# A change to a kernel

A Trainium2 kernel in raw Bass. Each change is traced through the code before it is run; then its result is given, and at the end why.

## The inputs

The reference program's inputs, by name, type and shape:

~~~text
x: float32 [8, 1024, 128]
adj: int32 [8, 1024, 1024]
L0_gnn_W: float32 [256, 128]
L0_gnn_b: float32 [128]
L1_gnn_W: float32 [128, 128]
L1_gnn_a: float32 [256, 1]
L2_gnn_W_w: float32 [128, 128]
L2_gnn_W_b: float32 [128]
L2_gnn_Q_w: float32 [128, 128]
L2_gnn_Q_b: float32 [128]
L2_gnn_K_w: float32 [128, 128]
L2_gnn_K_b: float32 [128]
L3_gnn_W: float32 [128, 128]
L3_gnn_a: float32 [32]
~~~

## The kernel

This version passes the check below. Parts that the changes do not touch are left out, as marked.

~~~python
import concourse.bass as bass
from concourse import mybir
from contextlib import ExitStack
F32 = mybir.dt.float32
BF16 = mybir.dt.bfloat16
F16 = mybir.dt.float16
I32 = mybir.dt.int32
U32 = mybir.dt.uint32
ALU = mybir.AluOpType
ACT = mybir.ActivationFunctionType
AX = mybir.AxisListType
P = 128
# ... lines 13 to 20 left out
SLOPE = 0.2
MASKED = 1.0e9
STEEP = 1.0e20
class Own:
    def __init__(self):
        self.value = 0
# ... lines 27 to 33 stand in the diff
    HEADS = 8
    HD = C // HEADS
    GAT = [(1, C), (HEADS, HD)]
    WH = C + 2 * HEADS
    SCORE_SCALE = 1.0 / float(C) ** 0.5
    RING = 2
# ... lines 40 to 44 left out
    with ExitStack() as ctx:
        def sb(name, shape, dt=F32):
            return ctx.enter_context(nc.sbuf_tensor(name, shape, dt))
        def ps(name, shape, dt=F32):
            return ctx.enter_context(nc.psum_tensor(name, shape, dt))
        def sem(name):
            return ctx.enter_context(nc.semaphore(name))
# ... lines 52 to 55 left out
        wcat = [sb("wcat1", [P, C + 2]), sb("wcat3", [P, C + 2 * HEADS])]
# ... lines 57 to 63 stand in the diff
        identb = sb("identb", [P, P], BF16)
        ident_big = sb("ident_big", [P, P], BF16)
        ones = sb("ones", [P, P])
# ... lines 67 to 70 left out
        before = sb("before", [P, P], F16)
# ... lines 72 to 102 left out
        xres = sb("xres", [P, T, C])
        h = sb("h", [P, T, C])
        h_t = sb("h_t", [P, N])
# ... lines 106 to 111 left out
        mask_t = sb("mask_t", [P, T, N], BF16)
        pos = sb("pos", [P, 2, T, N], BF16)
# ... lines 114 to 116 left out
        v = [v_sb[:, 0:T * 2 * (C + 1)].rearrange("p (t h w) -> p t h w", t=T, h=1),
# ... lines 118 to 129 stand in the diff
        a3_prod = o1[:, 1, 0:C].rearrange("p (h f) -> p h f", h=HEADS)
        o1_tot = sb("o1_tot", [P, 2, C + 1])
        recip = sb("recip", [P, T, HEADS])
# ... lines 133 to 138 left out
        hp = pos_f[:, 7 * N:8 * N].rearrange("p (t c) -> p t c", t=T)
# ... lines 140 to 144 left out
        o2 = sb("o2", [P, 2, C])
        ps_e = ps("ps_e", [P, 4, 512])
        ps_a = ps("ps_a", [P, 2, 512])
        ps_m = ps("ps_m", [P, 512])
        ps_n = ps("ps_n", [P, 512])
        wide_e = [ps_e[:, 2 * i:2 * i + 2, :].rearrange("p b w -> p (b w)") for i in (0, 1)]
        wide_a = ps_a[:, :, :].rearrange("p b w -> p (b w)")
        tiles_a = wide_a.rearrange("p (t w) -> p t w", t=T)
        mask_ps = [ps_e[:, i, :].bitcast(BF16) for i in range(2)]
# ... lines 154 to 159 stand in the diff
        consts = sem("consts")
# ... lines 161 to 193 left out
        x1_ready = sem("x1_ready")
# ... lines 195 to 197 left out
        mask_t_ready = sem("mask_t_ready")
        moments = sem("moments")
        act_own = sem("act_own")
        rstd_ready = sem("rstd_ready")
        shift_ready = sem("shift_ready")
        h_ready = sem("h_ready")
# ... lines 204 to 210 stand in the diff
        exps_ready = sem("exps_ready")
# ... lines 212 to 215 left out
        src_spread = sem("src_spread")
        ramp_ready = sem("ramp_ready")
        pos_ready = sem("pos_ready")
# ... lines 219 to 223 left out
        hp_done = sem("hp_done")
        hp_ready = sem("hp_ready")
# ... lines 226 to 234 left out
        x3_ready = sem("x3_ready")
# ... lines 236 to 243 left out
        v_att = sem("v_att")
# ... lines 245 to 249 left out
        NORM_SHIFT = (5, 7)
# ... lines 251 to 256 stand in the diff
            loads = [(w0_sb[:, :, :], w0.rearrange("(k p) o -> p k o", p=P)),
                     (b0_sb[:, :], b0.rearrange("(a n) -> a n", a=1)),
# ... lines 259 to 265 stand in the diff
                     (wcat[1][:, 0:C], w3), (a3_sb[:, :], a3)]
# ... lines 267 to 425 left out
        def _(act):
            act.preload_act_table_set("natural_log_exp_and_others")
            def deviation(mv_, rstd_, f, at, mom, rr):
                half = slice(HALF * f, HALF * f + HALF)
                act.wait_ge(mom, at + f + 1)
                act.activation(rstd_[:, half], mv_[:, half, 1], ACT.Ln, bias=eps_sb[:, 0:1])\
                    .then_inc(act_own, own.one())
                act.wait_ge(act_own, own.value)
                act.activation(rstd_[:, half], rstd_[:, half], ACT.Exp, scale=-0.5).then_inc(rr, 1)
            def normalise(src, dst, rstd_, shift_, f, at, rr, sr, ready):
                act.wait_ge(rr, at + f + 1)
                act.wait_ge(sr, at + f + 1)
                for t in range(HALF * f, HALF * f + HALF):
                    act.activation(dst[:, t, :], src[:, t, :], ACT.Relu, bias=shift_[:, t:t + 1],
                                   scale=rstd_[:, t:t + 1]).then_inc(ready, 1)
# ... lines 441 to 455 left out
            def turn_chosen(nb):
                act.wait_ge(chosen_turned, nb + 1)
                act.wait_ge(over_spread, nb * 2)
                act.activation(chosen_t[:, :], chosen_ps, ACT.Copy).then_inc(chosen_t_ready, 1)
            def layer_deviation(b, layer, f):
                deviation(mv, rstd, f, b * 6 + 2 * layer, moments, rstd_ready)
            def layer_norm(b, layer, f):
                normalise(xres if layer else x1, h, rstd, shift, f, b * 6 + 2 * layer, rstd_ready, shift_ready,
# ... lines 464 to 477 stand in the diff
            def split(b, g, group, k):
# ... lines 479 to 483 left out
                act.activation(vp[g][:, :, hs, k, :], v[g][:, :, hs, :], ACT.Copy).then_inc(part_ready, 1)
# ... lines 485 to 490 stand in the diff
                    act.activation(pos[:, head % 2, j, :], wide_e[head % 2 if g else 1], ACT.Relu,
                                   bias=big_dst[:, j, head:head + 1], scale=STEEP).then_inc(ramp_ready, 1)
            def turn_mask(b, j):
                act.wait_ge(mask_turned, b * T + j + 1)
                act.activation(mask_t[:, j, :], mask_ps[j % 2], ACT.Identity, bias=ones[:, 0:1], scale=1.0 / FAR)\
                    .then_inc(mask_t_ready, 1)
            def attention(b, has_next, has_far):
                nonlocal own
                own = Own()
# ... lines 500 to 515 stand in the diff
                    act.wait_ge(out1_done, b * T + t + 1)
                    if t >= 2:
                        act.wait_ge(x2_ready, b * T + t - 1)
                    act.activation(o1[:, t % 2, :], ps_a[:, t % 2, 0:2 * (C + 1)], ACT.Copy)\
# ... lines 520 to 527 left out
                turn(b, 1, 0)
                layer_norm(b, 1, 1)
                turn(b, 1, 1)
                act.wait_ge(qk_done, b * 2 + 1)
                act.activation(q_t, wide_e[0], ACT.Identity, bias=cols[:, 3:4], scale=SLOPE * SCORE_SCALE)\
# ... lines 533 to 540 stand in the diff
                        act.activation(e_sb[(t - 1) % 2], e_sb[(t - 1) % 2], ACT.Exp, bias=neg_max[:, t - 1:t],
                                       accum_out=row_sum[:, t - 1:t]).then_inc(probs_ready, 1)
                    if t < T:
                        act.wait_ge(scores_done, b * T + t + 1)
                        if t >= 2:
# ... lines 546 to 551 stand in the diff
                            act.wait_ge(out2_done, b * T + t - 2)
                        act.activation(p_t[(t - 1) % 2], wide_a, ACT.Copy).then_inc(probs_t_ready, 1)
# ... lines 554 to 575 left out
                for head in range(1, HEADS):
                    ramps(b, 1, head, range(0 if head > 1 else 3, T))
                    if has_next and head in AGG_COPY:
                        next_turn(b + 1, AGG_COPY.index(head))
                    if has_next and head - 2 in AGG_LINEAR:
                        layer_deviation(b + 1, 0, AGG_LINEAR.index(head - 2))
# ... lines 582 to 590 stand in the diff
            act.wait_ge(consts, 11)
# ... lines 592 to 606 left out
            act.wait_ge(act_own, own.value)
            act.sem_clear(act_own)
# ... lines 609 to 613 left out
        def _(pe):
            def rows(t):
                return slice(t * P, t * P + P)
            def next_turn_features(nb, first):
                if not first:
                    pe.wait_ge(v_ready, (nb - 1) * GROUP_COUNT + 1)
                for f in range(2):
                    pe.wait_ge(h0_ready, nb * T + HALF * (f + 1))
# ... lines 622 to 645 left out
            def next_turn(nb, f):
                pe.wait_ge(agg_ready, nb * T + HALF * (f + 1))
                pe.wait_ge(rest_done, nb * 2 + f + 1)
                if f:
                    pe.wait_ge(x1_ready, nb * 2 + 1)
# ... lines 651 to 653 left out
            def next_linear(nb, f):
                pe.wait_ge(h0_t_ready, nb * 2 + 2)
                pe.wait_ge(agg_t_ready, nb * 2 + f + 1)
                for t in range(HALF):
                    o, tile = ps_n[:, rows(t)], rows(HALF * f + t)
                    pe.matmul(o, h0_t[:, tile], w0_sb[:, 0, :], start=True, stop=False)
# ... lines 660 to 672 stand in the diff
                                     start=True, stop=True)
                return last
# ... lines 675 to 690 stand in the diff
                if head >= 2:
                    pe.wait_ge(pos_ready, b * T * (1 + HEADS) + T * k - T)
                wide(wide_e[head % 2 if g else 1], src_bc[:, k, :], h_t).then_inc(src_spread, 1)
            def turn_mask(b, parity, j):
                if j >= 2:
                    pe.wait_ge(mask_t_ready, b * T + j - 1)
                for t in range(T):
                    if j == 0:
                        pe.wait_ge(nmask_ready, b * T + t + 1)
# ... lines 700 to 710 stand in the diff
                    next_turn_features(b + 1, False)
                    pe.wait_ge(mask_t_ready, b * T + T)
# ... lines 713 to 715 left out
                for t in range(T):
                    if t >= 2:
                        pe.wait_ge(o1_ready, b * T + t - 1)
                    for part in range(2):
                        o = ps_a[:, t % 2, part * W:part * W + W]
                        for n in range(3 * T):
                            j, k = n // 3, n % 3
                            if t == 0 and part == 0 and k == 0:
                                pe.wait_ge(pos_ready, b * T * (1 + HEADS) + j + 1)
                            last = pe.matmul(o, pos[:, part, j, rows(t)], vp[0][:, j, 0, k, part * W:part * W + W],
                                             start=(n == 0), stop=(n == 3 * T - 1))
# ... lines 727 to 743 stand in the diff
                        if t >= 2:
                            pe.wait_ge(masked_ready, b * T + t - 1)
                        for f in range(2):
                            o, c = wide_e[t % 2][:, f * 512:f * 512 + 512], slice(f * 512, f * 512 + 512)
# ... lines 748 to 753 stand in the diff
                        if u == 0:
                            pe.wait_ge(hp_ready, b + 1)
# ... lines 756 to 760 left out
                    if t >= 2:
                        u = t - 2
                        pe.wait_ge(probs_t_ready, b * T + u + 1)
                        if u >= 2:
                            pe.wait_ge(x3_ready, b * T + u - 1)
                        elif u == 0 and has_next:
                            pe.wait_ge(h0_t_ready, (b + 1) * 2 + 2)
                        for j in range(T):
# ... lines 769 to 777 stand in the diff
                pe.wait_ge(v_ready, b * GROUP_COUNT + 3)
                W = HD + 1
                for head in range(HEADS):
                    if head:
                        pe.wait_ge(head_ready, b * HEADS + head)
                    for t in range(T):
                        for j in range(T):
                            if t == 0:
                                pe.wait_ge(pos_ready, b * T * (1 + HEADS) + T * (1 + head) + j + 1)
# ... lines 787 to 801 left out
                    if has_next and head in AGG_OVER:
                        spread_over(b + 1, AGG_OVER.index(head))
                    if has_next and head in AGG_LINEAR:
# ... lines 805 to 815 stand in the diff
            pe.transpose(ps_e[:, 2, 0:C], ww_sb[:, :], ident[:, :]).then_inc(setup_pe, 1)
# ... lines 817 to 826 left out
            for f in range(2):
                if f == 0:
                    pe.wait_ge(h0_t_ready, 2)
                next_turn(0, f)
# ... lines 831 to 837 stand in the diff
                    attention(even + parity, parity, True, True)
# ... lines 839 to 841 left out
        def _(dve):
            def moments_of(src, st_, mv_, f, own_sem, own, mom):
                tiles = range(HALF * f, HALF * f + HALF)
                for t in tiles:
                    dve.bn_stats(st_[:, t, :], src[:, t, :]).then_inc(own_sem, own.one())
# ... lines 847 to 850 left out
            def shift_of(mv_, rstd_, shift_, f, at, rr, sr):
                half = slice(HALF * f, HALF * f + HALF)
                dve.wait_ge(rr, at + f + 1)
                dve.scalar_tensor_tensor(out=shift_[:, half], in0=mv_[:, half, 0], scalar=-1.0, in1=rstd_[:, half],
                                         op0=ALU.mult, op1=ALU.mult).then_inc(sr, 1)
            def layer_moments(b, layer, f):
                dve.wait_ge(x3_ready if layer == 2 else x2_ready, b * T + HALF * f + HALF)
                moments_of(xres, st, mv, f, v_att, ch, moments)
            def layer_shift(b, layer, f):
                shift_of(mv, rstd, shift, f, b * 6 + 2 * layer, rstd_ready, shift_ready)
# ... lines 861 to 963 left out
            def reduce(nb, own, t):
                dve.wait_ge(gather_done[t % RING], nb * GATHER_SIGNALS + 16 * FEW * (t // RING + 1))
                rows = gathered[:, t % RING, :]
                for n in (6, 3):
                    fold(rows[:, 0:n * C], rows[:, 0:n * C], rows[:, n * C:2 * n * C]).then_inc(v_next, own.one())
                    dve.wait_ge(v_next, own.value)
                fold(rows[:, 0:C], rows[:, 0:C], rows[:, C:2 * C]).then_inc(v_next, own.one())
# ... lines 971 to 973 left out
                fold(agg[:, t, :], rows[:, 0:C], rows[:, 2 * C:3 * C]).then_inc(agg_ready, 1)
            def reduce_over(nb, own):
                dve.wait_ge(over_done, (nb + 1) * 16 * OVER)
                rows = over_rows[:, :]
                for n in (6, 3):
                    fold(rows[:, 0:n * C], rows[:, 0:n * C], rows[:, n * C:2 * n * C]).then_inc(v_next, own.one())
                    dve.wait_ge(v_next, own.value)
                fold(rows[:, 0:C], rows[:, 0:C], rows[:, C:2 * C]).then_inc(v_next, own.one())
                dve.wait_ge(v_next, own.value)
                fold(over_max[:, :], rows[:, 0:C], rows[:, 2 * C:3 * C]).then_inc(over_max_ready, 1)
            def next_over(nb, f):
                dve.wait_ge(over_spread, nb * 2 + f + 1)
                half = agg_t[:, f * 512:f * 512 + 512]
                fold(half, half, ps_n[:, :]).then_inc(agg_t_ready, 1)
            def next_finish(nb, f):
                dve.wait_ge(linear_done, nb * 2 + f + 1)
                dve.wait_ge(residual_loaded, nb * 16 + 16)
                s = slice(HALF * f, HALF * f + HALF)
# ... lines 992 to 1018 stand in the diff
                count = hs.stop - hs.start
                dve.wait_ge(exps_ready, b * 2 + g + 1)
                for t0, t1, bank in wh_banks:
                    wh = bank[:, 0:(t1 - t0) * WH].rearrange("p (t w) -> p t w", w=WH)[:, :, hs.start * Fd:hs.stop * Fd]
# ... lines 1023 to 1033 left out
            def split(b, g, group):
# ... lines 1035 to 1038 left out
                dve.tensor_tensor(rest, rest, vp[g][:, :, hs, 0, :], ALU.subtract).then_inc(rest_ready, 1)
            def split_last(b, g, group):
                hs = GROUPS[g][group]
                dve.wait_ge(part_ready, (b * GROUP_COUNT + g + group) * 2 + 2)
# ... lines 1043 to 1060 stand in the diff
                if t == 0:
                    dve.wait_ge(stored, ZERO_ROWS + b * 16)
                o, tot = o1[:, t % 2, :], o1_tot[:, t % 2, :]
                dve.scalar_tensor_tensor(out=tot, in0=o[:, W:2 * W], scalar=beta[:, t, 0:1], in1=o[:, 0:W],
                                         op0=ALU.mult, op1=ALU.add).then_inc(v_att, ch.one())
                dve.wait_ge(v_att, ch.value)
                dve.reciprocal(recip[:, t, 0:1], tot[:, C:W]).then_inc(v_att, ch.one())
                dve.wait_ge(v_att, ch.value)
                dve.scalar_tensor_tensor(out=xres[:, t, :], in0=tot[:, 0:C], scalar=recip[:, t, 0:1],
                                         in1=x1[:, t, :], op0=ALU.mult, op1=ALU.add).then_inc(x2_ready, 1)
            def masked_max(b, t):
# ... lines 1072 to 1079 left out
                dve.tensor_scalar(neg_max[:, t:t + 1], row_max[:, t:t + 1], -1.0, None, ALU.mult)\
                    .then_inc(neg_max_ready, 1)
            def combine2(b, t):
# ... lines 1083 to 1093 stand in the diff
                dve.tensor_reduce(all_out[:, t, :, :],
                                          ps_m[:, 0:3 * HEADS * W].rearrange("p (h k w) -> p h w k", h=HEADS, k=3),
                                          AX.X, ALU.add).then_inc(all_ready, 1)
            def sum_head(b, head):
# ... lines 1098 to 1100 left out
                W = 2 * (HD + 1)
# ... lines 1102 to 1108 stand in the diff
                plus = head_out[:, :, :, 0:W].rearrange("p h t w -> p t h w")
                minus = head_out[:, :, :, W:2 * W].rearrange("p h t w -> p t h w")
                a = all_out[:, :, :, :]
# ... lines 1112 to 1117 stand in the diff
                dve.reciprocal(recip[:, :, :], a[:, :, :, HD]).then_inc(combined_ready, 1)
# ... lines 1119 to 1123 left out
            def first_moments(b, f, own):
                dve.wait_ge(x1_ready, b * 2 + f + 1)
                moments_of(x1, st, mv, f, v_next, own, moments)
            def attention(b, parity, has_next, has_far):
                nonlocal ch
                ch = Own()
                nxt = Own()
                parts = iter(SEARCH_PARTS)
                sums = iter(range(T))
                def run_search(n=1):
                    for _ in range(n if has_far else 0):
                        search(b + 2, parity, nxt, *next(parts))
# ... lines 1136 to 1183 stand in the diff
                    if t == 7:
                        layer_shift(b, 2, 0)
# ... lines 1186 to 1192 stand in the diff
                split(b, 1, 0)
# ... lines 1194 to 1203 left out
                for head in range(HEADS):
# ... lines 1205 to 1212 left out
                    if has_next and head - 1 in AGG_OVER:
                        next_over(b + 1, AGG_OVER.index(head - 1))
                    if has_next and head - 1 in AGG_LINEAR:
                        f = AGG_LINEAR.index(head - 1)
                        next_finish(b + 1, f)
# ... lines 1218 to 1228 stand in the diff
                    dve.wait_ge(v_next, nxt.value)
                    dve.sem_clear(v_next)
            ch = None
            dve.wait_ge(consts, 11)
            nxt0 = Own()
# ... lines 1234 to 1241 left out
            dve.tensor_copy(identb[:, :], ident[:, :]).then_inc(sv, 1)
            dve.tensor_scalar(ident_big[:, :], ident[:, :], MASKED / FAR, None, ALU.mult).then_inc(sv, 1)
            for k in range(2):
                dve.tensor_tensor(a3_prod, wcat[1][:, 0:C].rearrange("p (h f) -> p h f", h=HEADS),
                                  a3_sb[:, k * HD:(k + 1) * HD].unsqueeze(1).broadcast_to([P, HEADS, HD]),
                                  ALU.mult).then_inc(sv, 1)
# ... lines 1248 to 1252 left out
            dve.tensor_copy(wcat[0][:, C:C + 2], ps_e[:, 3, 0:2]).then_inc(sv, 1)
            dve.wait_ge(sv, 7)
            dve.tensor_copy(src_bc[:, 0, :], wcat[0][:, C:C + 1].broadcast_to([P, P]))
            dve.tensor_copy(src_bc[:, 1:1 + HEADS, :],
                            wcat[1][:, C:C + HEADS].unsqueeze(2).broadcast_to([P, HEADS, P])).then_inc(sv, 1)
# ... lines 1258 to 1261 left out
            dve.tensor_tensor(cols[:, 1:3], cols[:, 1:3], ps_e[:, 1, 2 * C:2 * C + 2], ALU.add).then_inc(sv, 1)
            dve.wait_ge(sv, 10)
            dve.tensor_scalar(cols[:, 3:4], cols[:, 1:2], SLOPE * SCORE_SCALE, None, ALU.mult).then_inc(sv, 1)
            dve.tensor_copy(identh[:, :], ident[:, :]).then_inc(sv, 1)
            for _ in range(HALF + 3):
                search(0, 0, nxt0, *next(parts0))
            for f in range(2):
                next_moments(1, f, nxt0)
                next_shift(1, f)
            choose(0, 0, nxt0)
# ... lines 1272 to 1290 stand in the diff
                for parity in range(2):
# ... lines 1292 to 1295 left out
def kernel(**inputs):
# ... lines 1297 to 1300 left out
    def arr(name):
        return np.asarray(inputs[name])
    laid = {
# ... lines 1304 to 1309 stand in the diff
    }
    nc = bacc.Bacc("TRN2", target_bir_lowering=False, num_devices=1)
    arrays, args = {}, []
    for name, a in laid.items():
        a = np.ascontiguousarray(a)
# ... lines 1315 to 1320 left out
~~~

## The check

Each version is built for the chip and then run in the instruction-level simulator with its race detector on. The run must end, and the outputs must be finite and agree with the reference within bounds. A version can fail by a data race, a semaphore race, a deadlock, NaN or inf, wrong values, a read of memory that it has not written, or a refusal by the build. The simulator fills memory that was never written with NaN and refuses most reads of bytes that still belong to an earlier tile.

## Change 1, to the kernel above

~~~diff
--- before.py
+++ after.py
@@ -27,7 +27,7 @@
     def one(self):
         self.value += 1
         return 1
-def graph_layers_kernel(nc, x, adj, w0, b0, w1, w1_t, a1, ww_t, wb, qw_t, qb, kw_t, kb, w3, a3, out):
+def graph_layers_kernel(nc, x, adj, w0, b0, w1, w1_t, a1, ww_t, wb, wb_b, qw_t, qb, kw_t, kb, w3, a3, out):
     B, N, C = x.shape
     T = N // P
     HALF = T // 2
@@ -57,7 +57,7 @@
         src_bc = sb("src_bc", [P, 1 + HEADS, P])
         ww_sb = sb("ww_sb", [P, C])
         qk_w = sb("qk_w", [P, 2, C])
-        wb_row = sb("wb_row", [1, C])
+        wb_bc = sb("wb_bc", [P, C])
         cols = sb("cols", [P, 4])
         a3_sb = sb("a3_sb", [P, 2 * HD])
         ident = sb("ident", [P, P])
@@ -118,12 +118,12 @@
              v_sb[:, :].rearrange("p (t h w) -> p t h w", t=T, h=HEADS)]
         vp = [vp_sb[:, 0:T * 6 * (C + 1)].rearrange("p (t h k w) -> p t h k w", t=T, h=1, k=3),
               vp_sb[:, :].rearrange("p (t h k w) -> p t h k w", t=T, h=HEADS, k=3)]
+        dst_top = sb("dst_top", [P, HEADS])
         dmax = sb("dmax", [HEADS, 1])
         dmax_diag = sb("dmax_diag", [HEADS, HEADS])
-        dmax_all = sb("dmax_all", [P, HEADS])
-        dist = sb("dist", [P, T, HEADS])
+        ends = sb("ends", [P, T, 2 * HEADS])
         big_dst = sb("big_dst", [P, T, HEADS])
-        reach = sb("reach", [P, T, HEADS])
+        neg_dst = sb("neg_dst", [P, T])
         beta = sb("beta", [P, T, HEADS])
         o1 = sb("o1", [P, 2, 2 * (C + 1)])
         ww_turned = o1[:, 0, 0:C]
@@ -154,6 +154,7 @@
         rank_ps = ps_e[:, 0, 0:T + 1]
         listed_ps = ps_e[:, 0, 32:32 + OVER]
         chosen_ps = ps_e[:, 1, :].bitcast(F16)
+        turn_banks = [(ps_n[:, :], ps_n[:, :]), (ps_n[:, :], ps_m[:, :]), (ps_a[:, 0, :], ps_a[:, 1, :])]
         wh_banks = [(0, 3, ps_a[:, 0, :]), (3, 6, ps_a[:, 1, :]), (6, 8, ps_m[:, :])]
         GATHER_SIGNALS = 16 * FEW * T // RING
         weights_in = sem("weights_in")
@@ -204,7 +205,9 @@
         h_turned = sem("h_turned")
         h_t_ready = sem("h_t_ready")
         wh_done = sem("wh_done")
-        dst_done = sem("dst_done")
+        dst_top_ready = sem("dst_top_ready")
+        dst_top_turned = sem("dst_top_turned")
+        big_ready = sem("big_ready")
         diag_ready = sem("diag_ready")
         dmax_spread = sem("dmax_spread")
         dist_ready = sem("dist_ready")
@@ -251,6 +254,8 @@
         PAIR_TOP = (4, 5, 6)
         GROUPS = [[slice(0, 1)], [slice(0, 2), slice(2, HEADS)]]
         GROUP_COUNT = 3
+        COMPARED = 3
+        RAMPS = T * (1 + HEADS) - COMPARED
         block = ctx.enter_context(nc.Block())
         @block.sync
         def _(sp):
@@ -259,7 +264,7 @@
                      (w1_sb[:, :], w1), (wcat[0][:, 0:C], w1_t),
                      (a1_sb[:, :], a1),
                      (ww_sb[:, :], ww_t), (qk_w[:, 0, :], qw_t), (qk_w[:, 1, :], kw_t),
-                     (wb_row[:, :], wb.rearrange("(a n) -> a n", a=1)),
+                     (wb_bc[:, :], wb_b),
                      (cols[:, 0:1], wb.rearrange("(p a) -> p a", a=1)),
                      (cols[:, 1:2], qb.rearrange("(p a) -> p a", a=1)),
                      (cols[:, 2:3], kb.rearrange("(p a) -> p a", a=1)),
@@ -464,14 +469,14 @@
                           h_ready)
             def turn(b, layer, f):
                 act.wait_ge(h_turned, b * 6 + 2 * layer + f + 1)
-                act.activation(h_t[:, f * 512:f * 512 + 512], ps_a[:, f, :] if layer == 2 else (ps_n, ps_m)[f][:, :],
-                               ACT.Copy).then_inc(h_t_ready, 1)
+                act.activation(h_t[:, f * 512:f * 512 + 512], turn_banks[layer][f], ACT.Copy).then_inc(h_t_ready, 1)
             def exps(b, g):
                 H, Fd = GAT[g]
                 act.wait_ge(dist_ready, b * 2 + g + 1)
-                act.activation(v[g][:, :, :, Fd], dist[:, :, 0:H], ACT.Exp)
-                act.activation(v[g][:, :, :, 2 * Fd + 1], dist[:, :, 0:H], ACT.Exp, scale=SLOPE)
-                act.activation(beta[:, :, 0:H], reach[:, :, 0:H], ACT.Relu).then_inc(act_own, own.one())
+                dist, reach = ends[:, :, H:2 * H], ends[:, :, 0:H]
+                act.activation(v[g][:, :, :, Fd], dist, ACT.Exp)
+                act.activation(v[g][:, :, :, 2 * Fd + 1], dist, ACT.Exp, scale=SLOPE)
+                act.activation(beta[:, :, 0:H], reach, ACT.Relu).then_inc(act_own, own.one())
                 act.wait_ge(act_own, own.value)
                 act.activation(beta[:, :, 0:H], beta[:, :, 0:H], ACT.Exp, scale=SLOPE - 1.0)\
                     .then_inc(exps_ready, 1)
@@ -485,6 +490,7 @@
             def ramps(b, g, head, js):
                 k = head if g == 0 else 1 + head
                 act.wait_ge(src_spread, b * (1 + HEADS) + k + 1)
+                act.wait_ge(big_ready, b * 2 + g + 1)
                 if g and head >= 2:
                     act.wait_ge(head_done, b * HEADS + head - 1)
                 for j in js:
@@ -500,16 +506,15 @@
                 for j in (0, 1):
                     turn_mask(b, j)
                 exps(b, 0)
-                ramps(b, 0, 0, (0, 1))
-                for j in (2,):
+                for j in (2, 3):
                     turn_mask(b, j)
                 split(b, 0, 0, 0)
-                for j in (3, 4):
+                for j in (4, 5):
                     turn_mask(b, j)
                 split(b, 0, 0, 1)
-                for j in (5, 6, 7):
+                for j in (6, 7):
                     turn_mask(b, j)
-                ramps(b, 0, 0, range(2, T))
+                ramps(b, 0, 0, range(COMPARED, T))
                 if has_next:
                     next_turn_features(b + 1)
                 for t in range(T):
@@ -533,8 +538,6 @@
                     .then_inc(qk_ready, 1)
                 act.wait_ge(qk_done, b * 2 + 2)
                 act.activation(k_t, wide_e[1], ACT.Identity, bias=cols[:, 2:3]).then_inc(qk_ready, 1)
-                act.wait_ge(hp_done, b + 1)
-                act.activation(hp, tiles_a, ACT.Copy).then_inc(hp_ready, 1)
                 for t in range(T + 1):
                     if t:
                         act.wait_ge(neg_max_ready, b * T + t)
@@ -546,6 +549,9 @@
                             act.wait_ge(masked_ready, b * T + t - 1)
                         act.activation(e_relu[t % 2], wide_e[t % 2], ACT.Relu, scale=(1.0 - SLOPE) / SLOPE)\
                             .then_inc(relu_ready, 1)
+                    if t == 0:
+                        act.wait_ge(hp_done, b + 1)
+                        act.activation(hp, tiles_a, ACT.Copy).then_inc(hp_ready, 1)
                     if t:
                         act.wait_ge(probs_turned, b * T + t)
                         if t > 2:
@@ -582,9 +588,9 @@
                     if has_next and head == HEADS - 2:
                         layer_norm(b + 1, 0, 0)
                 if has_next:
+                    turn(b + 1, 0, 0)
                     layer_norm(b + 1, 0, 1)
-                    for f in range(2):
-                        turn(b + 1, 0, f)
+                    turn(b + 1, 0, 1)
                 act.wait_ge(act_own, own.value)
                 act.sem_clear(act_own)
             own = Own()
@@ -660,13 +666,14 @@
                     pe.matmul(o, agg_t[:, tile], w0_sb[:, 1, :], start=False, stop=False)
                     last = pe.matmul(o, ones[0:1, :], b0_sb[:, :], start=False, stop=True)
                 last.then_inc(linear_done, 1)
-            def turn(b, layer):
-                for f in range(2):
-                    pe.wait_ge(h_ready, b * 3 * T + T * layer + HALF * (f + 1))
-                    o = ps_a[:, f, :] if layer == 2 else (ps_n, ps_m)[f][:, :]
-                    for t in range(HALF):
-                        last = pe.transpose(o[:, rows(t)], h[:, HALF * f + t, :], ident[:, :])
-                    last.then_inc(h_turned, 1)
+            def turn(b, layer, f):
+                pe.wait_ge(h_ready, b * 3 * T + T * layer + HALF * (f + 1))
+                if layer == 0 and f:
+                    pe.wait_ge(h_t_ready, b * 6 + 1)
+                o = turn_banks[layer][f]
+                for t in range(HALF):
+                    last = pe.transpose(o[:, rows(t)], h[:, HALF * f + t, :], ident[:, :])
+                last.then_inc(h_turned, 1)
             def wide(o, lhs, rhs):
                 for f in range(2):
                     last = pe.matmul(o[:, f * 512:f * 512 + 512], lhs, rhs[:, f * 512:f * 512 + 512],
@@ -675,16 +682,19 @@
             def project(b, g):
                 H, Fd = GAT[g]
                 pe.wait_ge(h_t_ready, b * 6 + 4 * g + 2)
-                wide(wide_e[1][0:H, :], wcat[g][:, C + H:C + 2 * H], h_t).then_inc(dst_done, 1)
                 for t0, t1, bank in wh_banks:
                     for t in range(t0, t1):
                         o = bank[:, (t - t0) * WH:(t - t0) * WH + C + 2 * H]
                         last = pe.matmul(o, h_t[:, rows(t)], wcat[g][:, 0:C + 2 * H], start=True, stop=True)
                 last.then_inc(wh_done, 1)
+            def turn_max(b, g):
+                H, Fd = GAT[g]
+                pe.wait_ge(dst_top_ready, b * 2 + g + 1)
+                pe.transpose(ps_n[0:H, 0:P], dst_top[:, 0:H], ident[:, :]).then_inc(dst_top_turned, 1)
             def spread_max(b, g):
                 H, Fd = GAT[g]
                 pe.wait_ge(diag_ready, b * 2 + g + 1)
-                pe.matmul(ps_n[:, 0:H], ones[0:H, :], dmax_diag[0:H, 0:H], start=True, stop=True)\
+                pe.matmul(ps_n[:, P:P + H], ones[0:H, :], dmax_diag[0:H, 0:H], start=True, stop=True)\
                     .then_inc(dmax_spread, 1)
             def spread_source(b, g, head):
                 k = head if g == 0 else 1 + head
@@ -700,11 +710,11 @@
                     last = pe.transpose(mask_ps[j % 2][:, rows(t)], nmask[:, parity, t, rows(j)], identb[:, :])
                 last.then_inc(mask_turned, 1)
             def attention(b, parity, has_next, has_far):
-                project(b, 0)
                 for j in (0, 1):
                     turn_mask(b, parity, j)
+                turn_max(b, 0)
+                spread_source(b, 0, 0)
                 spread_max(b, 0)
-                spread_source(b, 0, 0)
                 for j in range(2, T):
                     turn_mask(b, parity, j)
                 if has_next:
@@ -727,17 +737,14 @@
                     last.then_inc(out1_done, 1)
                     if has_next and t == 1:
                         list_chosen(b + 1)
-                turn(b, 1)
+                for f in range(2):
+                    turn(b, 1, f)
                 pe.wait_ge(h_t_ready, b * 6 + 4)
                 if has_next:
                     pe.wait_ge(over_idx_ready, b + 2)
                     pe.wait_ge(chosen_t_ready, b + 2)
                 wide(wide_e[0], qk_w[:, 0, :], h_t).then_inc(qk_done, 1)
                 wide(wide_e[1], qk_w[:, 1, :], h_t).then_inc(qk_done, 1)
-                for t in range(T):
-                    pe.matmul(tiles_a[:, t, :], h_t[:, rows(t)], ww_sb[:, :], start=True, stop=False)
-                    last = pe.matmul(tiles_a[:, t, :], ones[0:1, :], wb_row[:, :], start=False, stop=True)
-                last.then_inc(hp_done, 1)
                 pe.wait_ge(qk_ready, b * 2 + 2)
                 for t in range(T + 2):
                     if t < T:
@@ -748,6 +755,10 @@
                             pe.matmul(o, q_t[:, rows(t)], k_t[:, c], start=True, stop=False)
                             last = pe.matmul(o, ident_big[:, :], nmask[:, parity, t, c], start=False, stop=True)
                         last.then_inc(scores_done, 1)
+                    if t == 0:
+                        for j in range(T):
+                            last = pe.matmul(tiles_a[:, j, :], h_t[:, rows(j)], ww_sb[:, :], start=True, stop=True)
+                        last.then_inc(hp_done, 1)
                     if 1 <= t <= T:
                         u = t - 1
                         pe.wait_ge(probs_ready, b * T + u + 1)
@@ -769,9 +780,11 @@
                             last = pe.matmul((ps_m, ps_n)[u % 2][:, 0:C], p_t[u % 2][:, rows(j)], hp[:, j, :],
                                              start=(j == 0), stop=(j == T - 1))
                         last.then_inc(out2_done, 1)
-                turn(b, 2)
+                for f in range(2):
+                    turn(b, 2, f)
                 project(b, 1)
                 spread_source(b, 1, 0)
+                turn_max(b, 1)
                 spread_max(b, 1)
                 spread_source(b, 1, 1)
                 pe.wait_ge(parts_done, b * GROUP_COUNT + 2)
@@ -805,11 +818,14 @@
                         next_linear(b + 1, AGG_LINEAR.index(head))
                     if has_next and head in AGG_TURN:
                         next_turn(b + 1, AGG_TURN.index(head))
+                    if has_next and head == HEADS - 2:
+                        pe.wait_ge(x1_ready, b * 2 + 4)
+                        turn(b + 1, 0, 0)
                 if has_next:
+                    turn(b + 1, 0, 1)
                     pe.wait_ge(all_ready, b * T + T)
                     pe.wait_ge(head_ready, b * HEADS + HEADS)
-                    pe.wait_ge(x1_ready, b * 2 + 4)
-                    turn(b + 1, 0)
+                    project(b + 1, 0)
             pe.wait_ge(consts, 11)
             pe.wait_ge(weights_in, N_WEIGHTS)
             pe.matmul(ps_e[:, 3, 0:2], w1_sb[:, :], a1_sb[:, :], start=True, stop=True).then_inc(setup_pe, 1)
@@ -831,7 +847,9 @@
                 spread_over(0, f)
                 next_linear(0, f)
             pe.wait_ge(x1_ready, 2)
-            turn(0, 0)
+            for f in range(2):
+                turn(0, 0, f)
+            project(0, 0)
             pe.wait_ge(setup_v, 11)
             with pe.Fori(0, B - 3, 2) as even:
                 for parity in range(2):
@@ -992,27 +1010,34 @@
                 dve.scalar_tensor_tensor(out=x1[:, s, :], in0=ps_n[:, :].rearrange("p (t c) -> p t c", c=C),
                                          scalar=0.0, in1=x1[:, s, :], op0=ALU.max, op1=ALU.add)\
                     .then_inc(x1_ready, 1)
-            def spread_max(b, g):
+            def node_ends(b, g):
                 H, Fd = GAT[g]
-                dve.wait_ge(dst_done, b * 2 + g + 1)
-                dve.tensor_reduce(dmax[0:H, :], wide_e[1][0:H, :], AX.X, ALU.max).then_inc(v_att, ch.one())
+                dve.wait_ge(wh_done, b * 2 + g + 1)
+                for t0, t1, bank in wh_banks:
+                    node = bank[:, 0:(t1 - t0) * WH].rearrange("p (t w) -> p t w", w=WH)
+                    last = dve.tensor_copy(ends[:, t0:t1, 0:2 * H], node[:, :, C:C + 2 * H])
+                last.then_inc(v_att, ch.one())
+                dve.wait_ge(v_att, ch.value)
+                dst = ends[:, :, H:2 * H]
+                dve.tensor_reduce(dst_top[:, 0:H], dst.rearrange("p t h -> p h t"), AX.X, ALU.max)\
+                    .then_inc(dst_top_ready, 1)
+                if g == 0:
+                    dve.tensor_scalar(neg_dst[:, :], ends[:, :, 1], -1.0, None, ALU.mult).then_inc(v_att, ch.one())
+                dve.tensor_scalar(big_dst[:, :, 0:H], dst, STEEP, None, ALU.mult).then_inc(big_ready, 1)
+            def top_end(b, g):
+                H, Fd = GAT[g]
+                dve.wait_ge(dst_top_turned, b * 2 + g + 1)
+                dve.tensor_reduce(dmax[0:H, :], ps_n[0:H, 0:P], AX.X, ALU.max).then_inc(v_att, ch.one())
                 dve.wait_ge(v_att, ch.value)
                 dve.tensor_scalar(dmax_diag[0:H, 0:H], ident[0:H, 0:H], dmax[0:H, 0:1], None, ALU.mult)\
                     .then_inc(diag_ready, 1)
             def distances(b, g):
                 H, Fd = GAT[g]
                 dve.wait_ge(dmax_spread, b * 2 + g + 1)
-                dve.tensor_copy(dmax_all[:, 0:H], ps_n[:, 0:H]).then_inc(v_att, ch.one())
-                dve.wait_ge(v_att, ch.value)
-                dve.wait_ge(wh_done, b * 2 + g + 1)
-                for t0, t1, bank in wh_banks:
-                    node = bank[:, 0:(t1 - t0) * WH].rearrange("p (t w) -> p t w", w=WH)
-                    src, dst = node[:, :, C:C + H], node[:, :, C + H:C + 2 * H]
-                    top_d = dmax_all[:, 0:H].unsqueeze(1).broadcast_to([P, t1 - t0, H])
-                    dve.tensor_tensor(reach[:, t0:t1, 0:H], src, top_d, ALU.add)
-                    dve.tensor_scalar(big_dst[:, t0:t1, 0:H], dst, STEEP, None, ALU.mult)
-                    last = dve.tensor_tensor(dist[:, t0:t1, 0:H], dst, top_d, ALU.subtract)
-                last.then_inc(dist_ready, 1)
+                dve.wait_ge(big_ready, b * 2 + g + 1)
+                top_d = ps_n[:, P:P + H].unsqueeze(1).broadcast_to([P, T, H])
+                dve.tensor_tensor(ends[:, :, H:2 * H], ends[:, :, H:2 * H], top_d, ALU.subtract)
+                dve.tensor_tensor(ends[:, :, 0:H], ends[:, :, 0:H], top_d, ALU.add).then_inc(dist_ready, 1)
             def scaled_values(b, g, group):
                 H, Fd = GAT[g]
                 hs = GROUPS[g][group]
@@ -1043,18 +1068,24 @@
                 dve.tensor_tensor(vp[g][:, :, hs, 2, :], v[g][:, :, hs, :], vp[g][:, :, hs, 1, :], ALU.subtract)\
                     .then_inc(parts_done, 1)
             def positive(b, head, j):
-                dve.wait_ge(ramp_ready, b * T * (1 + HEADS) + (1 + head) * T + j + 1)
+                dve.wait_ge(ramp_ready, b * RAMPS + T - COMPARED + head * T + j + 1)
                 here = pos[:, head % 2, j, :]
                 dve.tensor_tensor(here, here, mask_t[:, j, :], ALU.min).then_inc(pos_ready, 1)
-            def positive_and_other(b, j):
-                for i in (j, j + 1):
-                    dve.wait_ge(ramp_ready, b * T * (1 + HEADS) + i + 1)
-                    here = pos[:, 0, i, :]
-                    dve.tensor_tensor(here, here, mask_t[:, i, :], ALU.min).then_inc(v_att, ch.one())
-                for i in (j, j + 1):
-                    dve.wait_ge(v_att, ch.value - (j + 1 - i))
-                    dve.tensor_tensor(pos[:, 1, i, :], mask_t[:, i, :], pos[:, 0, i, :], ALU.subtract)\
-                        .then_inc(pos_ready, 1)
+            def first_positive(b, j):
+                here = pos[:, 0, j, :]
+                dve.wait_ge(mask_t_ready, b * T + j + 1)
+                if j < COMPARED:
+                    dve.wait_ge(src_spread, b * (1 + HEADS) + 1)
+                    dve.scalar_tensor_tensor(out=here, in0=wide_e[1], scalar=neg_dst[:, j:j + 1],
+                                             in1=mask_t[:, j, :], op0=ALU.is_gt, op1=ALU.mult)\
+                        .then_inc(v_att, ch.one())
+                else:
+                    dve.wait_ge(ramp_ready, b * RAMPS + j + 1 - COMPARED)
+                    dve.tensor_tensor(here, here, mask_t[:, j, :], ALU.min).then_inc(v_att, ch.one())
+            def first_other(b, j, behind):
+                dve.wait_ge(v_att, ch.value - behind)
+                dve.tensor_tensor(pos[:, 1, j, :], mask_t[:, j, :], pos[:, 0, j, :], ALU.subtract)\
+                    .then_inc(pos_ready, 1)
             def combine1(b, t):
                 W = C + 1
                 dve.wait_ge(o1_ready, b * T + t + 1)
@@ -1083,11 +1114,11 @@
                 dve.wait_ge(out2_done, b * T + t + 1)
                 dve.reciprocal(recip[:, t, 0:1], row_sum[:, t:t + 1]).then_inc(v_att, ch.one())
                 dve.wait_ge(v_att, ch.value)
-                dve.tensor_scalar(o2[:, t % 2, :], (ps_m, ps_n)[t % 2][:, 0:C], 0.0,
-                                          recip[:, t, 0:1], ALU.max, ALU.mult).then_inc(v_att, ch.one())
+                dve.scalar_tensor_tensor(out=o2[:, t % 2, :], in0=(ps_m, ps_n)[t % 2][:, 0:C], scalar=recip[:, t, 0:1],
+                                         in1=wb_bc[:, :], op0=ALU.mult, op1=ALU.add).then_inc(v_att, ch.one())
                 dve.wait_ge(v_att, ch.value)
-                dve.tensor_tensor(xres[:, t, :], xres[:, t, :], o2[:, t % 2, :], ALU.add)\
-                    .then_inc(x3_ready, 1)
+                dve.scalar_tensor_tensor(out=xres[:, t, :], in0=o2[:, t % 2, :], scalar=0.0, in1=xres[:, t, :],
+                                         op0=ALU.max, op1=ALU.add).then_inc(x3_ready, 1)
             def sum_all(b, t):
                 dve.wait_ge(all_done, b * T + t + 1)
                 W = HD + 1
@@ -1102,7 +1133,7 @@
                 dve.tensor_reduce(head_out[:, head, :, :],
                                   tiles_a[:, :, 0:3 * W].rearrange("p t (k w) -> p t w k", k=3),
                                   AX.X, ALU.add).then_inc(head_ready, 1)
-            def combine3(b):
+            def combine3(b, has_next):
                 W = HD + 1
                 dve.wait_ge(head_ready, b * HEADS + HEADS)
                 dve.wait_ge(all_ready, b * T + T)
@@ -1112,6 +1143,8 @@
                 dve.tensor_tensor(a, a, minus, ALU.subtract).then_inc(v_att, ch.one())
                 dve.wait_ge(v_att, ch.value)
                 dve.tensor_tensor(a, a, beta[:, :, :].unsqueeze(3).broadcast_to([P, T, HEADS, W]), ALU.mult).then_inc(v_att, ch.one())
+                if has_next:
+                    node_ends(b + 1, 0)
                 dve.wait_ge(v_att, ch.value)
                 dve.tensor_tensor(a, a, plus, ALU.add).then_inc(v_att, ch.one())
                 dve.wait_ge(v_att, ch.value)
@@ -1136,48 +1169,52 @@
                 def run_sum(n=1):
                     for _ in range(n if has_next else 0):
                         reduce(b + 1, nxt, next(sums))
-                run_sum(2)
-                spread_max(b, 0)
+                top_end(b, 0)
                 distances(b, 0)
                 scaled_values(b, 0, 0)
-                dve.wait_ge(mask_t_ready, b * T + 2)
-                positive_and_other(b, 0)
+                first_positive(b, 0)
                 split(b, 0, 0)
+                first_positive(b, 1)
+                first_other(b, 0, 1)
                 split_last(b, 0, 0)
-                dve.wait_ge(mask_t_ready, b * T + T)
-                for j in range(2, T, 2):
-                    positive_and_other(b, j)
+                first_positive(b, 2)
+                first_other(b, 1, 1)
+                for j in range(3, T):
+                    first_positive(b, j)
+                    first_other(b, j - 1, 1)
+                first_other(b, T - 1, 0)
                 if has_next:
                     choose(b + 1, 1 - parity, nxt)
                 run_sum()
                 for t in range(T):
                     combine1(b, t)
+                    if t in (1, 5):
+                        run_sum()
                     if t == 2 and has_next:
                         list_over(b + 1, 1 - parity)
                     if t == 3:
                         layer_moments(b, 1, 0)
                     if t == 5:
                         layer_shift(b, 1, 0)
-                    if t == 6:
-                        run_sum()
                 layer_moments(b, 1, 1)
                 layer_shift(b, 1, 1)
                 if has_far:
                     for f in range(2):
                         next_moments(b + 2, f, nxt)
-                if has_next:
-                    reduce_over(b + 1, nxt)
+                run_sum()
                 for t in range(T + 2):
                     if t < T:
                         masked_max(b, t)
                     if t >= 2:
                         combine2(b, t - 2)
+                    if t == 2 and has_next:
+                        reduce_over(b + 1, nxt)
                     if has_far and t == 3:
                         for f in range(2):
                             next_shift(b + 2, f)
-                    if t in (2, 5):
+                    if t == 5:
                         run_sum()
-                    if t in (1, 3, 4, 6, 7, 8, 9):
+                    if t in (1, 3, 4, 6, 7):
                         run_search()
                     if t == 5:
                         layer_moments(b, 2, 0)
@@ -1186,7 +1223,9 @@
                 layer_moments(b, 2, 1)
                 layer_shift(b, 2, 1)
                 run_search(2)
-                spread_max(b, 1)
+                run_sum()
+                node_ends(b, 1)
+                top_end(b, 1)
                 distances(b, 1)
                 scaled_values(b, 1, 0)
                 positive(b, 0, 0)
@@ -1218,11 +1257,11 @@
                         first_moments(b + 1, f, nxt)
                     if has_next and head in NORM_SHIFT:
                         layer_shift(b + 1, 0, NORM_SHIFT.index(head))
-                    if head in (2, 3, 4, 6, 7):
+                    if head in (1, 2, 3, 4, 5, 6, 7):
                         run_search()
                 sum_head(b, HEADS - 1)
                 sum_all(b, HEADS - 1)
-                combine3(b)
+                combine3(b, has_next)
                 dve.wait_ge(v_att, ch.value)
                 dve.sem_clear(v_att)
                 if has_next:
@@ -1272,19 +1311,26 @@
             parts0 = iter(SEARCH_PARTS)
             list_over(0, 0)
             search(1, 1, nxt0, *next(parts0))
+            def begin(f):
+                next_over(0, f)
+                next_finish(0, f)
+                first_moments(0, f, nxt0)
+                layer_shift(0, 0, f)
             for t in range(T):
                 reduce(0, nxt0, t)
                 if t == HALF:
                     reduce_over(0, nxt0)
+                if t == HALF + 1:
+                    begin(0)
                 for _ in range(2):
                     if t < T - 2:
                         search(1, 1, nxt0, *next(parts0))
             search(1, 1, nxt0, *next(parts0))
-            for f in range(2):
-                next_over(0, f)
-                next_finish(0, f)
-                first_moments(0, f, nxt0)
-                layer_shift(0, 0, f)
+            begin(1)
+            ch = Own()
+            node_ends(0, 0)
+            dve.wait_ge(v_att, ch.value)
+            dve.sem_clear(v_att)
             dve.wait_ge(v_next, nxt0.value)
             dve.sem_clear(v_next)
             with dve.Fori(0, B - 3, 2) as even:
@@ -1304,6 +1350,7 @@
         "x": arr("x"), "adj": arr("adj"), "w0": arr("L0_gnn_W"), "b0": arr("L0_gnn_b"),
         "w1": arr("L1_gnn_W"), "w1_t": arr("L1_gnn_W").T, "a1": arr("L1_gnn_a").reshape(2, 128).T,
         "ww_t": arr("L2_gnn_W_w").T, "wb": arr("L2_gnn_W_b"),
+        "wb_b": np.broadcast_to(arr("L2_gnn_W_b"), (128, 128)),
         "qw_t": arr("L2_gnn_Q_w").T, "qb": arr("L2_gnn_Q_b"),
         "kw_t": arr("L2_gnn_K_w").T, "kb": arr("L2_gnn_K_b"),
         "w3": arr("L3_gnn_W"), "a3": np.broadcast_to(arr("L3_gnn_a"), (128, 32)),
~~~

### Trace

**Step 1. Hunks in order.**
- Signature, `laid`: new input `wb_b` after `wb`. `wb_row` becomes `wb_bc` [P, C].
- Buffers: `dst_top`, `ends`, `neg_dst` come; `dmax_all`, `dist`, `reach` go.
- `turn_banks`: layer 0 uses ps_n twice, layer 1 ps_n/ps_m, layer 2 ps_a.
- Semaphores: `dst_done` goes; `dst_top_ready`, `dst_top_turned`, `big_ready` come. `RAMPS` is 72 - 3 = 69.
- Scalar: `exps` reads `ends`; ramps for head 0 run j = 3..7; the `hp` copy moves after the first relu; layer 0 turns interleave with norms.
- Tensor: `turn` per half, `project` loses the wide matmul, `turn_max` is new, `project(b+1, 0)` moves to the end of attention, hp loses its bias matmul.
- Vector: `node_ends`, `top_end`, in-place `distances`, `first_positive`/`first_other`, bias in `combine2`, regrouped sums and searches, a split setup.

**Step 2. Are the bias and its load right?** The load list keeps its length, since one entry replaces another, and `wb_b` is 128 by 128 like `wb_bc`. The old hp carried wb; softmax rows sum to 1 after `recip`, so `ps * recip + wb_bc`, then `max 0` plus `xres`, is the same algebra. Each of the two instructions has at most one PSUM input. The Vector wait on the weights is left out, but that engine already reads `a3_sb` from the same list. Arithmetic agrees.

**Step 3. Counts on `ramp_ready`.** Per batch, layer 1 gives j = 3..7, five increments, then 8 heads times 8 give 64: 69. `first_positive(b,3)` waits b*69 + 1 and j = 7 waits b*69 + 5. `positive(b,0,0)` waits b*69 + 5 + 1; head 7, j 7 waits b*69 + 69. `pos_ready` still gets 8 from `first_other` and 64 from the heads, in j order, which suits `b * T * (1 + HEADS) + j + 1`.

**Step 4. `first_other` and its lag.** `first_positive(0)` takes value n and `first_positive(1)` takes n+1 or more. `first_other(0, 1)` waits `ch.value - 1`, at least n. The same holds for j = 1..6, and the last call waits the full value. All increments of `v_att` come from Vector, so no foreign increment can meet the wait.

**Step 5. End values across batches.** `node_ends(b+1, 0)` sits in `combine3`. It overwrites `ends` (last read by `exps(b,1)`, whose `exps_ready` Vector awaited), `big_dst` (last read by ramps of head 7, awaited through `ramp_ready`) and `dst_top` (read by `turn_max`, awaited through `dst_top_turned`). Could it disturb `beta`, still needed in `combine3`? It never writes `beta`; `exps(b+1,0)` does, behind `dist_ready` of the next attention. The copies into `ends` are awaited on `v_att` before the reduce. `neg_dst` increments `v_att`, and the next wait in `combine3` covers it; for batch 0 the wait before `dve.sem_clear(v_att)` does. In `distances` the in-place subtract follows `big_ready`; its PSUM input is `top_d` alone.

**Step 6. PSUM ps_n, ps_a, ps_m.** `turn(b+1,0,0)` writes ps_n at head 6 after `pe.wait_ge(x1_ready, b * 2 + 4)`, so `next_finish` has read it. The second half waits `h_t_ready` at (b+1)*6 + 1, the Scalar copy of the first. `project(b+1,0)` waits `all_ready` and `head_ready`, freeing ps_m and ps_a, and waits `h_t_ready` + 2, freeing ps_n for `turn_max`. `spread_max` writes columns 128 on only after `diag_ready`, which follows Vector's read of columns 0..127. A second start=True in that bank clears bits only, as the Trainium skill's PSUM page has it, and nothing accumulates there. For g = 1, ps_n was last read by `combine2(7)`, ahead of the second layer-2 norm, which `turn(b,2,1)` awaits.

**Step 7. h_t overwritten early?** Scalar now writes half 0 for b+1 soon after head 7. The last `spread_source` (k = 8) reads h_t, but Scalar's ramps for head 7 wait `src_spread` for k = 8 first and precede the turn on that queue. Ordered.

**Step 8. Does anything wait in a circle?** Tensor at head 6 needs x1 and `h_ready`; Scalar gives the norm after ramps of head 6, which need `head_done` only through head 4. Vector needs `layer_shift(b+1,0,0)` at head 5. Then Tensor reaches head 7. `node_ends` needs `project(b+1,0)`, whose waits on `all_ready` and `head_ready` are met before `combine3`. At attention start, `turn_max` needs no new Vector work, and `spread_max` needs `top_end`, now Vector's first act. The hp matmuls follow `scores_done` of t = 0; Scalar copies after that relu, and Tensor waits `hp_ready` at u = 0. No cycle.

**Step 9. Setup.** `begin(0)` now runs after `reduce` t = 5, before t = 6 and 7. It needs `agg_ready` 4 (met), `over_max` (done at t = 4), and `rstd_ready` from Scalar. If Scalar's setup ran `next_turn(0,1)` before `layer_deviation(0,0,0)`, it would wait for sums that Vector has not made. Those lines (592 to 606) are left out; the order cannot be settled. `project(0,0)` reads `wcat[0][:, C:C+2]` before `setup_v` 11, but Vector wrote it and awaited sv 7 before the x1 increments that Tensor awaits.

**Step 10. Work counts.** Printed sums: 6 before (2+1+1+2), 6 after (1+2+1+1+1). Searches: 7+2+5 before, 5+2+7 after. Equal.

**Step 11. wide_e[1] read by two engines.** Vector reads it in `first_positive` 0..2 and Scalar in ramps 3..7. Scalar's second `split` waits Vector's `rest_ready`, which follows `first_positive(0)`; but `first_positive(2)` comes after `split_last`, and no semaphore holds ramps j = 3 behind it. Both are reads, so no data depends on the order. On silicon the PSUM page counts overlapping Scalar and Vector reads of one bank and quadrant as a collision. Whether the detector counts read with read is not shown. Scalar has turns 6 and 7 to do meanwhile, Vector `split_last`; overlap is possible. This stays open.

**Step 12. Compare in place of a ramp.** `(src > -dst) * mask_t` yields the mask where src + dst is positive, the value relu with STEEP and min gave. in0 is PSUM, in1 and the scalar SBUF: legal.

**Step 13. Weighing.** No count, value or ordering of writes is broken. Riskiest new write is h_t and ps_n reuse, closed by the `src_spread`, `h_t_ready` and `x1_ready` waits. Two residues remain: the unordered shared reads of ps_e banks 2 and 3, ranked first, and the unseen Scalar setup order, a possible hang. Neither is certain on the printed lines, so a pass is forecast.

Verdict before the run: it passes the check (chance of passing: 67 in 100).

### Result

The version failed with a data race.

~~~text
PsumBankConflict: PSUM bank conflict (core 0): Activation READ(ps_e) and the earlier DVE READ(ps_e) both use PSUM bank 2, partitions 0-31, and nothing orders them: the earlier instruction is DVE instruction #455 and engine Activation is only synchronized with DVE instructions through #454.
Prior Instruction I-16341 : DVE TensorScalarPtr wait:S[src_spread]>=R[DVE_tmp_16322] out=[dt.bfloat16@pos_set+1024:[[16384, 128], [1, 1024]]] in=[dt.float32@ps_e_set+1024:[[2048, 128], [1, 1024]], dt.float32@neg_dst_set+1:[[8, 128], [1, 1]], dt.bfloat16@mask_t_set+1024:[[8192, 128], [1, 1024]]] op0=AluOpType.is_gt reverse0=False op1=AluOpType.mult reverse1=False apply_transpose=False is_tensor_scalar_addr=False is_scalar_tensor_tensor=True is_tensor_tensor_scan=False negate_second_output=False  update:S[v_att]++1
Current Instruction I-7675 : ACT Activation wait:S[big_ready]>=R[Activation_tmp_7629] out=[dt.bfloat16@pos_set+3072:[[16384, 128], [1, 1024]]] in=[dt.float32@ps_e_set+1024:[[2048, 128], [1, 1024]], dt.float32@big_dst_set+24:[[64, 128], [1, 1]], 100000000000000000000, 0] func=ActivationFunctionType.Relu  update:S[ramp_ready]++1
~~~

## Trying a fix

Step 11 found it. DVE #455, writing `pos` at 1024, is `first_positive(b, 1)`; Activation's output at 3072 is ramp j = 3, synchronized only through #454. Scalar must wait for all three compares; `pos_ready` at `COMPARED - 1`, raised by `first_other(b, 1, 1)` behind `first_positive(b, 2)`, supplies that.

~~~diff
--- before.py
+++ after.py
@@ -515,4 +515,5 @@
                 for j in (6, 7):
                     turn_mask(b, j)
+                act.wait_ge(pos_ready, b * T * (1 + HEADS) + COMPARED - 1)
                 ramps(b, 0, 0, range(COMPARED, T))
                 if has_next:
~~~

The second `pos_ready` increment of a batch is issued after `first_positive(b, 2)`, so every compare's read of `wide_e[1]` precedes the first ramp. Vector needs only the mask turns and splits that Scalar issued earlier, so no circle forms, and `first_positive(b, 3)` still waits afterwards. Only Vector raises `pos_ready`, 72 per batch. The remaining risk is a later fault that this one hid, in the reuse of `ps_n` or `ps_a`. Chance of passing: 82 in 100.

The patched version passed the check.

The run confirms that Scalar's wait on `pos_ready` ends the conflict; it was not run on a chip. The patch cures the fault, giving up the overlap of ramp j = 3 with the compares, and adds a wait for `first_other(b, 1, 1)`. "Vector needs only the mask turns and splits" is false: `scaled_values` awaits `exps_ready`, and the compares await Tensor's `src_spread`. No circle forms all the same: Scalar issues `exps(b, 0)` before the new wait, and Tensor issues `spread_source(b, 0, 0)` before the mask turns from j = 2 on. The waits at the head of `split` are left out, so for those only the run, which ended, bears this out.

## Why change 1 failed

The deciding rule is the detector's, and the Trainium skill's PSUM page agrees: two engines on one bank and quadrant collide, reads against reads included. By that page, reads that overlap on the chip would raise the collision error (not run). Before the change Scalar alone read the source scores in `wide_e[1]`; Vector took the ramps' results from `pos` in SBUF, behind `ramp_ready`.

The trace in hindsight. Step 11 found the place, then left it open. "Both are reads, so no data depends on the order" is false: the PSUM page measured Scalar-read with Vector-read raising the collision error on 20 of 20 executes, and colliding readers mostly got wrong data. "Whether the detector counts read with read is not shown" then became a reason to forecast a pass, although the step had already found no ordering semaphore. The talk of turns 6 and 7 running meanwhile is timing, not order.

The step followed `first_positive(2)`; the pair reported is j = 1, which also follows `split(b, 0, 0)` and is equally free. Its claim that a `rest_ready` wait holds Scalar behind j = 0 rests on a line that is not printed; the message's #454 fits it.

Step 13 ranked this first yet called it not certain, where an unordered pair is enough for the detector. Step 9's possible setup hang concerns lines that the repair leaves alone, and the patched version passed in the simulator.

To carry over. When a change makes a second engine access a PSUM bank and quadrant that another engine already accesses, look for a semaphore, or a chain of them, that orders the two accesses. Scalar and Vector reads of one bank and quadrant that nothing orders conflict even though neither writes.
